# Vision network: deformable sampling, linear attention, binary convolution, non-local attention

A Trainium2 kernel in Tile, and a series of changes to it. Each change is traced through the code, then its result is given.

The kernel runs four images through four layers, and `sample` does the deformable sampling over 19 blocks of up to 224 positions, in rounds of 14 positions by 9 points. In each round the Pool queue gathers table rows into `g`, TensorE multiplies them by the `wm` weights that VectorE built in `weigh`, and the sums land in a quarter of the `acc` bank. ScalarE then copies a quarter to `at`, TensorE transposes it into `dp`, ScalarE spreads it into `dT`, and `project`, `add` and `finish` complete a block. The dictionary `later` files each of these last calls, from `moved` to `finish`, under the round in which it is to be issued, and `beside` weaves other generators' steps between rounds. Instructions on the engines named in `ordered` keep that order, while semaphores and slot waits are added from the tiles that each instruction touches.

## The inputs

The reference program's inputs, by name, type and shape:

~~~text
x: float32 [4, 256, 64, 64]
L0_conv_conv_w: float32 [256, 256]
L0_conv_bn1_g: float32 [256]
L0_conv_bn1_b: float32 [256]
L0_conv_bn1_m: float32 [256]
L0_conv_bn1_v: float32 [256]
L0_conv_dw_w: float32 [256, 1, 3, 3]
L0_conv_dw_b: float32 [256]
L0_conv_dwbn_g: float32 [256]
L0_conv_dwbn_b: float32 [256]
L0_conv_dwbn_m: float32 [256]
L0_conv_dwbn_v: float32 [256]
L0_conv_off_w: float32 [72, 256]
L0_conv_off_b: float32 [72]
L0_conv_mask_w: float32 [36, 256]
L0_conv_mask_b: float32 [36]
L0_conv_inproj_w: float32 [256, 256]
L0_conv_inproj_b: float32 [256]
L0_conv_outproj_w: float32 [256, 256]
L0_conv_outproj_b: float32 [256]
L0_conv_bn2_g: float32 [256]
L0_conv_bn2_b: float32 [256]
L0_conv_bn2_m: float32 [256]
L0_conv_bn2_v: float32 [256]
L0_conv_se_down_w: float32 [64, 256]
L0_conv_se_down_b: float32 [64]
L0_conv_se_up_w: float32 [256, 64]
L0_conv_se_up_b: float32 [256]
L0_conv_fc1_w: float32 [1024, 256]
L0_conv_fc1_b: float32 [1024]
L0_conv_fc2_w: float32 [256, 1024]
L0_conv_fc2_b: float32 [256]
L1_conv_qkv_w: float32 [768, 256, 1, 1]
L1_conv_qkv_bn_scale: float32 [768]
L1_conv_qkv_bn_bias: float32 [768]
L1_conv_agg_dw_w: float32 [768, 1, 5, 5]
L1_conv_agg_dw_b: float32 [768]
L1_conv_agg_pw_w: float32 [768, 1, 1, 1]
L1_conv_agg_pw_b: float32 [768]
L1_conv_proj_w: float32 [256, 512, 1, 1]
L1_conv_proj_bn_scale: float32 [256]
L1_conv_proj_bn_bias: float32 [256]
L2_conv_weights: float32 [589824, 1]
L3_conv_theta_w: float32 [128, 256]
L3_conv_theta_b: float32 [128]
L3_conv_phi_w: float32 [128, 256]
L3_conv_phi_b: float32 [128]
L3_conv_g_w: float32 [128, 256]
L3_conv_g_b: float32 [128]
L3_conv_wz_w: float32 [256, 128]
L3_conv_wz_b: float32 [256]
~~~

## The kernel

This version passes the check below. Parts that the changes do not touch are left out, as marked.

~~~python
from contextlib import ExitStack
from functools import partial
from itertools import cycle
import concourse.bass as bass
import concourse.tile as tile
from concourse import mybir
from concourse.masks import make_identity
F32 = mybir.dt.float32
I32 = mybir.dt.int32
AF = mybir.ActivationFunctionType
ALU = mybir.AluOpType
AX = mybir.AxisListType
PSUM = bass.MemoryType.PSUM
DRAM = bass.MemoryType.DRAM
P = 128
N, C, H, W = 4, 256, 64, 64
HW = H * W
KT = C // P
NB = HW // 512
NT = HW // P
G, PT = 4, 9
Q = G * PT
CT = 8
NCH = NT // CT
RP, WR, BR = 14, 4, 16
MOVED, TURNED, SPREAD, PROJECTED = 2, 4, 6, 7
RS, BP = RP * PT, RP * BR
BLOCKS = [(p0, min(BP, HW - p0)) for p0 in range(0, HW, BP)]
OB = 16
TY, TX = H + 2, W + 3
LEADS = 12, 14, 16, 18
SLOPE = 0.01
CONVOLVE, OFFSETS, BINARY = NB * 9 + 26, 60, 62
FEED = NB * 40 + 8
LINEAR, LAST = 930, 620
STEPS = 900
CONV, SECOND = NB * 22.5 + 11, 555
EPS_BN = 1e-5
EPS_GN = 1e-5
EPS_ATT = 1e-5
VEC = {}
# ... lines 42 to 51 left out
NVEC = _at
ROWS = {"inproj_b": (0, C), "offmask_b": (C, 3 * Q), "g_b": (C + 3 * Q, P)}
NROWS = C + 3 * Q + P
CON = {"bd": (0, P), "oh": (P, 16), "bx": (P + 16, Q), "by": (P + 16 + Q, CT * Q),
       "gi": (P + 16 + Q + CT * Q, Q), "sel": (P + 16 + 2 * Q + CT * Q, 4 * P),
       "own": (P + 16 + 2 * Q + CT * Q + 4 * P, OB)}
NCON = P + 16 + 2 * Q + CT * Q + 4 * P + OB
class Net:
    def __init__(self, ctx, tc, a, out):
        self.tc, self.nc, self.a, self.out, self.kept = tc, tc.nc, a, out, []
        e = ctx.enter_context
        self.cp = e(tc.tile_pool(name="const", bufs=1, side="left"))
        self.ps1 = e(tc.tile_pool(name="ps1", bufs=1, space=PSUM))
        self.mm = e(tc.tile_pool(name="mm", bufs=3, space=PSUM))
        self.banks, self.alone = cycle(["mm"]), False
        self.dp = e(tc.tile_pool(name="scratch", bufs=1, space=DRAM))
    def ps(self, name="ps"):
        tag = next(self.banks)
        return (self.mm if tag == "mm" else self.ps1).tile([P, 512], F32, name=name, tag=tag)
    def long(self):
        return self.ps1.tile([P, 512], F32, name="ps", tag=next(self.idle)) if self.alone else self.ps()
    def rsqrt(self, pool, v, eps, cols, name):
        nc = self.nc
        ve = pool.tile([P, cols], F32, name=name + "_ve")
        nc.vector.tensor_scalar(ve, v, eps, None, ALU.add)
        r = pool.tile([P, cols], F32, name=name + "_r")
        nc.scalar.activation(r, ve, AF.Sqrt)
        nc.vector.reciprocal(r, r)
        t = pool.tile([P, cols], F32, name=name + "_t")
# ... lines 81 to 83 left out
        nc.vector.tensor_tensor(r, r, t, ALU.mult)
        return r
    def stats(self, st, x, b):
        for k in range(KT):
            self.nc.vector.bn_stats(st[:, k, b, :], x[:, k])
    def groupnorm(self, pool, st, name):
        nc = self.nc
        mv = pool.tile([P, KT, 2], F32, name=name + "_mv")
# ... lines 92 to 96 left out
        mg = pool.tile([P, KT], F32, name=name + "_mg")
        nc.vector.tensor_copy(mg, pg[:, 0:KT])
        d = pool.tile([P, KT], F32, name=name + "_d")
# ... lines 100 to 106 left out
        bi = pool.tile([P, KT], F32, name=name + "_bi")
        nc.vector.scalar_tensor_tensor(bi, mg, -1.0, sc, ALU.mult, ALU.mult)
        yield 4
        return sc, bi
    def folded(self, pool, out, w, sc, bi, name):
        nc = self.nc
        n = w.shape[2] // P
        ps = self.ps(name + "_pb")
        for m in range(n):
            for k in range(KT):
                nc.tensor.matmul(ps[:, m:m + 1], w[:, k, m * P:(m + 1) * P], bi[:, k:k + 1], start=k == 0, stop=k == KT - 1)
        add = pool.tile([P, n], F32, name=name + "_add")
        nc.vector.tensor_copy(add, ps[:, 0:n])
        for k in range(KT):
            nc.scalar.activation(out[:, k], w[:, k], AF.Identity, scale=sc[:, k:k + 1])
        return add
    def block(self, pool, src, b, name, **more):
        t = pool.tile([P, KT, 512], F32, name=name, **more)
        self.nc.sync.dma_start(t, src[:, :, b * 512:(b + 1) * 512])
        return t
    def vec(self, name, i=0, n=1):
        at = VEC[name][0] + i
        return self.v[:, at:at + n]
    def con(self, name):
        at, n = CON[name]
        return self.cn[:, at:at + n]
    def row(self, name):
        at, n = ROWS[name]
        return self.rows[:, at:at + n]
    def depthwise(self, acc, src, w, k, rows, cols, r0, bias=None, step=lambda cost: cost, out=None):
        nc = self.nc
        for t in range(k * k):
            s = src[:, r0 + t // k:r0 + t // k + rows, t % k:t % k + cols]
            wt = w[:, t:t + 1]
            if t:
                to = acc if out is None or t < k * k - 1 else out
                nc.vector.scalar_tensor_tensor(to, s, wt, acc, ALU.mult, ALU.add)
            elif bias is not None:
                nc.vector.tensor_scalar(acc, s, wt, bias, ALU.mult, ALU.add)
            else:
                nc.vector.tensor_scalar(acc, s, wt, None, ALU.mult)
            if self.alone or t % 3 == 2 or t == k * k - 1:
                yield step(1.3 if self.alone else 3.9)
    def products(self, pool, acc, src, w, k, rows, cols, r0, bias, step):
        nc = self.nc
        for t in range(k * k):
            s = src[:, r0 + t // k:r0 + t // k + rows, t % k:t % k + cols]
            if t:
                m = pool.tile([P, rows, cols], F32, name="m", tag="product", bufs=3)
                nc.scalar.activation(m, s, AF.Copy, scale=w[:, t:t + 1])
                nc.gpsimd.tensor_tensor(acc, acc, m, ALU.add)
            else:
                nc.scalar.activation(acc, s, AF.Identity, bias=bias, scale=w[:, t:t + 1])
            yield step(0.5)
    def setup(self):
        nc, cp, a = self.nc, self.cp, self.a
        self.v = cp.tile([P, NVEC], F32, name="vec")
        nc.sync.dma_start(self.v, a["vec"])
        self.cn = cp.tile([P, NCON], F32, name="con")
        nc.sync.dma_start(self.cn, a["con"])
        self.rows = cp.tile([P, NROWS], F32, name="rows")
        nc.sync.dma_start(self.rows, a["rows"])
        self.ow = cp.tile([P, G, C], F32, name="ow")
        nc.sync.dma_start(self.ow, a["outproj_wT"])
        self.ident = cp.tile([P, P], F32, name="ident")
        make_identity(nc, self.ident)
        self.ones = cp.tile([P, P], F32, name="ones")
        nc.vector.memset(self.ones, 1.0)
        self.bd8 = cp.tile([P, P], F32, name="bd8")
# ... lines 176 to 178 left out
        sh = cp.tile([P, 6], F32, name="bn_sh")
# ... lines 180 to 189 left out
        self.low1 = cp.tile([P, 8], F32, name="low1")
        nc.vector.tensor_scalar(self.low1, self.vec("fc1_b", n=8), SLOPE, None, ALU.mult)
        self.b5 = cp.tile([P, 6], F32, name="b5")
        nc.vector.tensor_tensor(self.b5, self.vec("agg_dw_b", n=6), self.vec("agg_pw_w", n=6), ALU.mult)
        nc.vector.tensor_tensor(self.b5, self.b5, self.vec("agg_pw_b", n=6), ALU.add)
        self.zero = cp.tile([P, TX * 2], F32, name="zero")
        nc.vector.memset(self.zero, 0.0)
        dt = self.dp.tile
        im = range(N)
        self.tab = [dt([G, TY, TX, 2, 64], F32, name=f"tab{n}") for n in im]
# ... lines 200 to 206 left out
    def binarise(self):
        nc = self.nc
        parts = [(k, slice(t, t + 3)) for k in range(KT) for t in range(0, 9, 3)]
        with self.tc.tile_pool(name="bin", bufs=1, side="left") as sp, \
                self.tc.tile_pool(name="bin2", bufs=2, side="left") as bp:
            def real(part):
                k, t = part
                w = bp.tile([P, 3, C], F32, name="w")
                nc.sync.dma_start(w, self.a["w2T"][:, k, t])
                return w
            sums = sp.tile([P, 6, C], F32, name="sums")
            for i, part in enumerate(parts):
                w = real(part)
                yield 1
                t = bp.tile([P, 3, C], F32, name="t")
# ... lines 222 to 227 left out
            scale = sp.tile([P, C], F32, name="scale")
            nc.scalar.activation(scale, ps[:, 0:C], AF.Copy, scale=1.0 / (C * 9))
            yield 2
            for part in parts:
                w = real(part)
                yield 1
                t = bp.tile([P, 3, C], F32, name="t")
                s = bp.tile([P, 3, C], F32, name="s")
# ... lines 236 to 243 left out
                u = bp.tile([P, 4, C], F32, name="u")
# ... lines 245 to 252 left out
    def weights(self, pool):
        nc = self.nc
        w = {}
        for key, name, n in (("cw", "conv_wT", C), ("iw", "inproj_wT", C), ("mw", "offmask_wT", 3 * Q)):
            w[key] = pool.tile([P, KT, n], F32, name=key)
            nc.sync.dma_start(w[key], self.a[name])
        ps = self.ps()
        for m in range(KT):
            dg = pool.tile([P, P], F32, name=f"dg{m}")
# ... lines 262 to 266 left out
    def convolve(self, n, w, sp, bp, pads, used):
        nc, a = self.nc, self.a
        src = a["x"][n].rearrange("(k p) s -> p k s", p=P)
        st = sp.tile([P, KT, NB, 6], F32, name="st")
# ... lines 271 to 278 left out
        cw = sp.tile([P, KT, C], F32, name="cwf")
        sh = self.folded(sp, cw, w["cw"], sc, bi, "g0")
        nc.vector.tensor_tensor(sh, sh, self.sh[:, 0:KT], ALU.add)
        low = sp.tile([P, KT], F32, name="low")
# ... lines 283 to 295 left out
        rw = lambda v: v.rearrange("p (r w) -> p r w", w=W)
        later, now = {}, 0
        def after(lag, f, *args):
            later.setdefault(now + lag, []).append(partial(f, *args))
        def write(to, v):
            if n:
                nc.sync.dma_start(to, v)
            else:
                self.kept.append((to, v))
        def convolved(b, x, yb, m):
            ps = self.ps1.tile([P, 512], F32, name="cv", tag="vk")
            for k in range(KT):
                nc.tensor.matmul(ps, cw[:, k, m * P:(m + 1) * P], x[:, k], start=k == 0, stop=k == KT - 1)
            t = bp.tile([P, 512], F32, name="lk")
            after(1, lambda: nc.scalar.activation(t, ps, AF.Identity, bias=low[:, m:m + 1], scale=SLOPE))
            after(1, lambda: nc.vector.scalar_tensor_tensor(yb[:, m], ps, sh[:, m:m + 1], t, ALU.add, ALU.max))
            after(2, spread, b, yb, m)
        def spread(b, yb, m):
            self.spread({c: p[:, m] for c, p in own.items()}, rw(yb[:, m]), b, 1)
            if m:
                write(self.y_d[n][:, :, b * 512:(b + 1) * 512], yb)
                c, h = divmod(b, 2)
                for ready in [c - 1] * (b > 0 and not h) + [c] * (b == NB - 1):
                    pads.append((n, ready, own.pop(ready)))
        def projected(b, x, yb, xo, j2):
            ps = self.ps().rearrange("p (r o) -> p r o", o=C)
            for r in range(2):
                for h in range(2):
                    at = (4 * h + 2 * j2 + r) * W
                    for k in range(KT):
                        nc.tensor.matmul(ps[64 * h:64 * h + 64, r], yb[:, k, at:at + W], w["iw"][:, k], start=k == 0, stop=k == KT - 1)
            after(1, added, b, x, yb, xo, j2, ps)
        def added(b, x, yb, xo, j2, ps):
            gc = lambda v: v.rearrange("p r (g c) -> p r g c", g=G)
            nc.vector.tensor_tensor(xo[:, :, 2 * j2:2 * j2 + 2].rearrange("p g r c -> p r g c"), gc(ps),
                                    gc(self.row("inproj_b").unsqueeze(1).to_broadcast([P, 2, C])), ALU.add)
            nc.vector.scalar_tensor_tensor(x[:, j2], yb[:, j2], self.vec("fc2_b", j2), x[:, j2], ALU.add, ALU.add)
            if not j2:
                return
            for h in range(2):
                v = xo[64 * h:64 * h + 64]
# ... lines 337 to 343 left out
        def steps():
            last = None
            for b in range(NB + 1):
                if b < NB:
                    x = xs[b]
                    yb = bp.tile([P, KT, 512], F32, name="yc", bufs=3)
                for m in range(KT):
                    if b < NB:
                        if not m and (not b or b % 2 and b // 2 + 1 < NCH):
                            need[now + 1] = (b + 1) // 2
                        convolved(b, x, yb, m)
                    yield 2
                    if last:
                        if not m:
                            xo = bp.tile([P, G, 4, 64], F32, name="xo")
# ... lines 359 to 362 left out
        for cost in steps():
            yield cost
            now += 1
            if now in need:
                while len(own) + len(pads) - len(used) > 2:
                    yield 0
                own[need[now]] = new(need[now])
            for f in later.pop(now, ()):
                f()
    def shifts(self, first, last, mw, bp, pads, used):
        for i in range(first, last):
            while i >= len(pads):
                yield 0
            yield from self.offsets(*pads[i], mw, bp, used)
    def padded(self, pool, k, rows, pad, c, name="pad", **more):
        t = pool.tile([P, k, rows, W + 2 * pad], F32, name=name, **more)
        edges = [t[:, :, :, 0:pad], t[:, :, :, W + pad:]]
        edges += [t[:, :, 0:pad, pad:W + pad]] * (c == 0) + [t[:, :, rows - pad:, pad:W + pad]] * (c == NCH - 1)
        for v in edges:
            self.nc.vector.memset(v, 0.0)
        return t
    def spread(self, pads, v, b, pad, first=None):
        nc = self.nc
        c, h = divmod(b, 2)
        own = pads[c][:, pad + 8 * h:pad + 8 * h + 8, pad:W + pad]
        if first:
            first(own)
        else:
            nc.scalar.copy(own, v)
        if h and c + 1 < NCH:
            nc.scalar.copy(pads[c + 1][:, 0:pad, pad:W + pad], (own if first else v)[:, 8 - pad:8])
        if c and not h:
            nc.scalar.copy(pads[c - 1][:, 16 + pad:, pad:W + pad], (own if first else v)[:, 0:pad])
    def offsets(self, n, c, y, mw, bp, used):
        nc = self.nc
        t = bp.tile([P, KT, 1024], F32, name="t", bufs=1)
        for k in range(KT):
            acc = self.ps1.tile([P, 16, W], F32, name="agg", tag="agg")
            yield from self.depthwise(acc, y[:, k], self.w3[:, k], 3, 16, W, 0, bias=self.sh[:, 2 + k:3 + k])
            yield 2
            nc.scalar.activation(t[:, k], acc.rearrange("p r w -> p (r w)"), AF.Identity, scale=SLOPE)
            yield 2
            nc.vector.tensor_tensor(t[:, k], acc.rearrange("p r w -> p (r w)"), t[:, k], ALU.max)
            yield 3
        used.append(c)
        off = bp.tile([P, CT, 2 * Q], F32, name="off")
        ml = bp.tile([P, CT, Q], F32, name="ml")
        for h in range(2):
            ps = self.ps().rearrange("p (j o) -> p j o", o=P)
            for j in range(4):
                at = (4 * h + j) * P
                for k in range(KT):
                    nc.tensor.matmul(ps[:, j, 0:3 * Q], t[:, k, at:at + P], mw[:, k], start=k == 0, stop=k == KT - 1)
            ob = self.row("offmask_b").unsqueeze(1).to_broadcast([P, 4, 3 * Q])
            nc.vector.tensor_tensor(off[:, 4 * h:4 * h + 4], ps[:, :, 0:2 * Q], ob[:, :, 0:2 * Q], ALU.add)
# ... lines 418 to 420 left out
    def coordinates(self, bp, n, c, off, ml):
        nc = self.nc
        M = CT * Q
        loc = bp.tile([P, 2, M], F32, name="loc")
# ... lines 425 to 428 left out
        nc.vector.scalar_tensor_tensor(tq(loc[:, 1]), o4[:, :, :, 1], float(2 * CT * c), tq(self.con("by")), ALU.add, ALU.add)
        nc.vector.tensor_scalar(loc, loc, -1.0, float(W), ALU.max, ALU.min)
        li = bp.tile([P, 2, M], I32, name="li")
        nc.vector.tensor_copy(li, loc)
        f0 = bp.tile([P, 2, M], F32, name="f0")
        nc.vector.tensor_copy(f0, li)
        gt = bp.tile([P, 2, M], F32, name="gt")
# ... lines 436 to 440 left out
        t1 = bp.tile([P, M], F32, name="t1")
        nc.vector.scalar_tensor_tensor(t1, f0[:, 1], float(TX), f0[:, 0], ALU.mult, ALU.add)
        sd = bp.tile([P, CT, PT, G * 5], F32, name="sd")
# ... lines 444 to 449 left out
        mx = bp.tile([P, CT * G], F32, name="mx")
        bc = lambda v: v.unsqueeze(2).to_broadcast([P, CT * G, PT])
        nc.vector.tensor_reduce(mx, mg, AX.X, ALU.max)
        nc.vector.tensor_tensor(mg, mg, bc(mx), ALU.subtract)
        nc.scalar.activation(mg, mg, AF.Exp)
# ... lines 455 to 461 left out
        for xt, wx in ((0, w0[:, 0]), (1, loc[:, 0])):
            ax = bp.tile([P, M], F32, name="ax")
# ... lines 464 to 470 left out
    def sample(self, n, ssum):
        nc, sp = self.nc, self.sp
        table = self.tab[n].rearrange("g y x s c -> (g y x) (s c)")
        blocks, images, at, dp, dT, po, later = {}, {}, {}, {}, {}, {}, {}
        def quarters(name):
            t = self.ps1.tile([P, 4, P], F32, name=name, tag=name)
            return cycle([t[:, i] for i in range(4)])
        accs, dps = quarters("acc"), quarters("dp")
        def load(b):
            p0, np_ = BLOCKS[b]
            whole, part = np_ // RP, np_ % RP
            nr = whole + (part > 0)
            sl = sp.tile([P, BR, G * 5], F32, name="sl")
            rows = self.s_d[n][p0 * PT:p0 * PT + nr * RS, :].rearrange("(r p) f -> p r f", p=RS)
            more = self.s_d[n][p0 * PT + RS:p0 * PT + (nr + 1) * RS, :].rearrange("(r p) f -> p r f", p=RS)
            nc.sync.dma_start(sl[0:RS, 0:nr], rows)
            nc.sync.dma_start(sl[RS:P, 0:nr], more[0:P - RS])
            rounds = [(r, RP) for r in range(whole)] + [(whole, part)] * (part > 0)
            blocks[b] = sl, rounds
        def weigh(b, r):
            sl, rounds = blocks[b]
            nu = min(WR, len(rounds) - r)
            wm = self.gp.tile([P, WR, 4 * G, OB], F32, name="wm")
            sh = [P, nu, 4 * G, OB]
            nc.vector.tensor_tensor(
                wm[:, 0:nu], self.con("own").unsqueeze(1).unsqueeze(1).to_broadcast(sh),
                sl[:, r:r + nu, G:].unsqueeze(3).to_broadcast(sh), ALU.mult)
            return wm
        def gathered(sl, wm, acc, r):
            r4 = r % WR
            g = self.gp.tile([P, G, 256], F32, name="g", bufs=7)
            for i in range(G):
                nc.gpsimd.indirect_dma_start(
                    out=g[:, i, :], out_offset=None, in_=table,
                    in_offset=bass.IndirectOffsetOnAxis(ap=sl.bitcast(I32)[:, r, i:i + 1], axis=0))
            for x in range(2):
                for i in range(G):
                    nc.tensor.matmul(acc[32 * i:32 * i + 32, :], wm[:, r4, 4 * i + 2 * x:4 * i + 2 * x + 2, :],
                                     g[:, i, x * P:(x + 1) * P], start=x == 0, stop=x == 1)
        def moved(acc, u):
            at[u] = sp.tile([P, P], F32, name="at", bufs=3)
            nc.scalar.copy(at[u], acc)
        def turned(u):
            t = next(dps)
            nc.tensor.transpose(t, at.pop(u), self.ident)
            dp[u] = t.rearrange("p (g s o) -> p g s o", g=G, s=2)
        def spread(b, r, m, u):
            if b not in dT:
                p0, np_ = BLOCKS[b]
                dT[b] = sp.tile([P, G, BP], F32, name="dT", bufs=1)
                images[b] = sp.tile([P, KT, BP], F32, name="yb")
                nc.sync.dma_start(images[b][:, :, 0:np_], self.y_d[n][:, :, p0:p0 + np_])
            for s in range(2):
                hs = slice(64 * s, 64 * s + 64)
                nc.scalar.copy(dT[b][hs, :, RP * r:RP * r + m], dp[u][hs, :, s, 0:m])
        def project(b, m):
            np_ = BLOCKS[b][1]
            po[m] = self.ps("po")
            for k in range(G):
                nc.tensor.matmul(po[m][:, 0:np_], self.ow[:, k, m * P:(m + 1) * P], dT[b][:, k, 0:np_], start=k == 0, stop=k == G - 1)
        def add(b, m):
            ym = images[b][:, m, 0:BLOCKS[b][1]]
            nc.vector.tensor_tensor(ym, po[m][:, 0:BLOCKS[b][1]], ym, ALU.add)
        def finish(b, m):
            p0, np_ = BLOCKS[b]
            ym = images[b][:, m, 0:np_]
            nc.scalar.activation(ym, ym, AF.Identity, bias=self.sh[:, 4 + m:5 + m],
                                 scale=self.inv[:, 4 + m:5 + m], accum_out=ssum[:, m, b:b + 1])
            if m == KT - 1:
                nc.sync.dma_start(self.x2_d[n][:, :, p0:p0 + np_], images[b][:, :, 0:np_])
        load(0)
        order = [(b, r) for b, (_, np_) in enumerate(BLOCKS) for r in range(-(-np_ // RP))]
        wm = weigh(0, 0)
        for i, (b, r) in enumerate(order):
            for f in later.pop(i, ()):
                f()
            sl, rounds = blocks[b]
            acc = next(accs)
            gathered(sl, wm, acc, r)
            if r == 0 and b + 1 < len(BLOCKS):
                load(b + 1)
            ends = r + 1 == len(rounds)
            if r % WR == 0:
                if r + WR < len(rounds):
                    nxt = weigh(b, r + WR)
                elif b + 1 < len(BLOCKS):
                    nxt = weigh(b + 1, 0)
            todo = [(MOVED, partial(moved, acc, i)), (TURNED, partial(turned, i)), (SPREAD + max(0, KT - r), partial(spread, b, *rounds[r], i))]
            if ends:
                todo += [(PROJECTED + m + j, partial(f, b, m)) for m in range(KT) for j, f in enumerate((project, add, finish))]
            for j, f in todo:
                later.setdefault(i + j, []).append(f)
            if r % WR == WR - 1 or ends:
                wm = nxt
            yield 1
        for i in sorted(later):
            for f in later[i]:
                f()
    def feedforward(self, n, ssum, st):
        nc, tc, a = self.nc, self.tc, self.a
        with tc.tile_pool(name=f"fa{n}", bufs=1, side="right") as sp, \
                tc.tile_pool(name=f"fb{n}", bufs=2, side="right") as bp:
            f1 = sp.tile([P, KT, 4 * C], F32, name="f1")
            nc.sync.dma_start(f1, a["fc1_wT"])
            f2 = sp.tile([P, 4 * KT, C], F32, name="f2")
            nc.sync.dma_start(f2, a["fc2_wT"])
            sd = sp.tile([P, KT, 64], F32, name="sd")
            nc.sync.dma_start(sd, a["se_down_wT"])
            su = sp.tile([64, C], F32, name="su")
            nc.sync.dma_start(su, a["se_up_wT"])
            mean = sp.tile([P, KT], F32, name="mean")
# ... lines 582 to 586 left out
            dn = sp.tile([64, 1], F32, name="dn")
            nc.scalar.activation(dn, ps[0:64, 0:1], AF.Relu, bias=self.vec("se_down_b")[0:64])
            yield 2
            ex = sp.tile([P, KT], F32, name="ex")
# ... lines 591 to 598 left out
            def leave():
                if waits:
                    waits.pop()()
            def hidden(hm, m, ps, t):
                nc.vector.scalar_tensor_tensor(hm[:, m], ps, self.vec("fc1_b", m), t, ALU.add, ALU.max)
            def total(b, m, ps, xy):
                nc.vector.tensor_tensor(xy[:, m], xy[:, m], ps, ALU.add)
                if m == KT - 1:
                    self.stats(st, xy, b)
                    nc.sync.dma_start(self.x3_d[n][:, :, b * 512:(b + 1) * 512], xy)
            for b in range(NB):
                x2 = self.block(bp, self.x2_d[n], b, "x2f")
                xy = self.block(bp, self.xy_d[n], b, "xyf")
                hm = bp.tile([P, 4 * KT, 512], F32, name="hm", bufs=1)
                for m in range(4 * KT):
# ... lines 614 to 616 left out
                    t = bp.tile([P, 512], F32, name="lk")
                    nc.scalar.activation(t, ps, AF.Identity, bias=self.low1[:, m:m + 1], scale=SLOPE)
                    leave()
                    waits.append(partial(hidden, hm, m, ps, t))
                    yield 2.5
                leave()
                for m in range(KT):
                    ps = self.ps()
                    for k in range(4 * KT):
                        nc.tensor.matmul(ps, f2[:, k, m * P:(m + 1) * P], hm[:, k], start=k == 0, stop=k == 4 * KT - 1)
                        if k % 4 == 3:
                            leave()
                            yield 5
                    waits.append(partial(total, b, m, ps, xy))
            leave()
    def layer1(self, n, st, st2):
# ... lines 633 to 635 left out
        with tc.tile_pool(name=f"la{n}", bufs=1, side="right") as sp, \
                tc.tile_pool(name=f"lb{n}", bufs=2, side="right") as bp:
            qw = sp.tile([P, KT, 3 * C], F32, name="qw")
            nc.sync.dma_start(qw, a["qkv_wT"])
            pw = sp.tile([P, 4, C], F32, name="pw")
# ... lines 641 to 646 left out
            ln = sp.tile([P, 4, P], F32, name="ln")
            ld = sp.tile([P, 4, 2, 32], F32, name="ld")
            nc.vector.memset(ld, 0.0)
            later, count, aside = [], 0, None
            room = lambda bufs, more=1: bufs + more * self.alone
            def step(cost, chains=False):
                nonlocal count
                count += chains
                if later and (not self.alone or count % 2 or not chains):
                    later.pop(0)()
                if chains:
                    if count % 8 == 6 if self.alone else count in LEADS:
                        next(made, None)
                    if count % 2 and aside:
                        next(aside, None)
                return cost
            sums = self.ps1.tile([P, 2, 2, P], F32, name="vk", tag="vk")
            ks = [sp.tile([P, 2, NB], F32, name=f"ks{t}") for t in range(2)]
            ready = []
            def rows():
                for t, tiles in enumerate(((2, 4), (3, 5), (0, 1))):
                    new = lambda c: [self.padded(bp, 1, 20, 2, c, f"pad{i}", bufs=room(3, 2)) for i in range(2)]
                    pads = {0: new(0)}
                    for b in range(NB):
                        c, h = divmod(b, 2)
                        x = self.block(bp, self.x3_d[n], b, "xr")
                        if h and c + 1 < NCH:
                            pads[c + 1] = new(c + 1)
                        got = []
                        for i, m in enumerate(tiles):
# ... lines 677 to 681 left out
                            if t < 2:
                                v = bp.tile([P, 512], F32, name="v", tag=f"v{i}")
                                added = {} if i else {"accum_out": ks[t][:, 0, b:b + 1]}
                                nc.scalar.activation(v, ps, AF.Relu, **bn, **added)
                                self.spread(dst, rw(v), b, 2)
                                got.append(v)
                            else:
                                self.spread(dst, None, b, 2, lambda own: nc.scalar.activation(own, rw(ps), AF.Relu, **bn))
                            if i:
                                if got:
                                    outer(t, 0, *got, t == 0 and b == 0, False)
                                for j in [c - 1] * (b > 0 and not h) + [c] * (b == NB - 1):
                                    ready.append((t, tiles, j, [p[:, 0] for p in pads.pop(j)]))
                            yield
            def aggregate(pd, i, name, done, relu=True, **more):
                acc = self.ps1.tile([P, 16, W], F32, name="agg", tag="agg")
                out = bp.tile([P, 16, W], F32, name=name, tag="ag", bufs=3)
                yield from self.depthwise(acc, pd, self.w5[:, i], 5, 16, W, 0, bias=self.b5[:, i:i + 1],
                                          step=lambda cost: step(cost, True), out=out)
                end(out, done, relu, **more)
            def products(pd, i, name, done, relu=True, **more):
                out = bp.tile([P, 16, W], F32, name=name, tag="av2", bufs=3)
                yield from self.products(bp, out, pd, self.w5[:, i], 5, 16, W, 0, self.b5[:, i:i + 1], lambda cost: cost)
                end(out, done, relu, **more)
            def end(out, done, relu, **more):
                if relu:
                    later.append(lambda: nc.scalar.activation(out, out, AF.Relu, **more))
                done(out)
            def outer(t, kind, kv, vv, first, last):
                at = [slice(i, i + 256) for i in range(0, kv.shape[1], 256)]
                kts = []
                def turned(cs):
                    pt = self.ps("pt").rearrange("p (s j c) -> p s j c", s=2, j=2)
                    for j in range(2):
                        nc.tensor.transpose(pt[:, 0, j], kv[:, cs][:, j * P:(j + 1) * P], self.ident)
                        nc.tensor.transpose(pt[:, 1, j], vv[:, cs][:, j * P:(j + 1) * P], self.ident)
                    kts.append(bp.tile([P, 2, 2, P], F32, name="kt", tag="kt", bufs=4))
                    nc.scalar.copy(kts[-1], pt)
                def added(i):
                    for j in range(2):
                        nc.tensor.matmul(sums[:, t, kind], kts[i][:, 0, j], kts[i][:, 1, j],
                                         start=first and i + j == 0, stop=last and i + 1 == len(at) and j == 1,
                                         skip_group_check=True)
                def both(i):
                    if i < len(at):
                        turned(at[i])
                    if i:
                        added(i - 1)
                later.extend(partial(both, i) for i in range(len(at) + 1))
            def summed(t):
                for kind in range(2):
                    j = 2 * kind + t
                    nc.vector.tensor_tensor(ln[:, j], sums[:, t, kind], self.con("bd"), ALU.mult)
                    kk = sp.tile([P, 1], F32, name=f"kk{j}")
                    nc.vector.tensor_reduce(kk, ks[t][:, kind, 0:(NB, NCH)[kind]], AX.X, ALU.add)
                    for h in range(2):
                        nc.vector.tensor_scalar(ld[:, j, h, 16 * h:16 * h + 16], self.con("oh"), kk, None, ALU.mult)
            def output(c, qp, aq):
                qh = [[q[:, 2 + 8 * h:10 + 8 * h, 2:W + 2] for q in qp] + [v[:, 8 * h:8 * h + 8, :] for v in aq] for h in range(2)]
                rd, xv, ot = [], [], {}
                def dens():
                    pd = self.ps("den")
                    for h in range(2):
                        for j in range(4):
                            nc.tensor.matmul(pd[32 * j:32 * j + 32], ld[:, j, h], qh[h][j], start=h == 0, stop=h == 1)
                    rd.append(bp.tile([P, 512], F32, name="rd", tag="v1"))
                    nc.vector.tensor_scalar(rd[0], pd, EPS_ATT, None, ALU.add)
                    nc.vector.reciprocal(rd[0], rd[0])
                def head(h, j):
                    if not j:
                        xv.append(self.block(bp, self.x3_d[n], 2 * c + h, "xq", bufs=1))
                    pn = self.ps("num")
                    nc.tensor.matmul(pn, ln[:, j], qh[h][j], start=True, stop=True)
                    hs, i = slice(64 * (j // 2), 64 * (j // 2) + 64), 2 * h + j % 2
                    pb = self.ps("rden")
                    nc.tensor.matmul(pb, self.con("sel")[hs, i * P:(i + 1) * P], rd[0][hs], start=True, stop=True)
                    ot[h, j] = bp.tile([P, 512], F32, name="ot", tag="kt", bufs=4)
                    nc.scalar.copy(ot[h, j], pn)
                    nc.vector.tensor_tensor(ot[h, j], ot[h, j], pb, ALU.mult)
                def proj(h, m):
                    b, x = 2 * c + h, xv[h]
                    ps = self.ps()
                    for j in range(4):
                        nc.tensor.matmul(ps, pw[:, j, m * P:(m + 1) * P], ot[h, j], start=j == 0, stop=j == 3)
                    r = bp.tile([P, 512], F32, name="pr", tag="v0")
                    nc.scalar.activation(r, ps, AF.Relu, bias=self.vec("proj_b", m), scale=self.vec("proj_s", m))
                    nc.vector.tensor_tensor(x[:, m], x[:, m], r, ALU.add)
                    if m == KT - 1:
                        self.stats(st2, x, b)
                        nc.sync.dma_start(self.x4_d[n][:, :, b * 512:(b + 1) * 512], x)
# ... lines 772 to 781 left out
                    def done(i, v, t=t, c=c, pd=pd, got=got):
                        got[i] = v
                        if len(got) < 2:
                            return
                        if t == 2:
                            return output(c, pd, [got[0], got[1]])
                        outer(t, 1, fl(got[0]), fl(got[1]), False, c == NCH - 1)
                        if c == NCH - 1:
                            later.append(partial(summed, t))
# ... lines 791 to 799 left out
            def chain():
                while not (args := next(every)):
                    yield step(3)
                return args
# ... lines 804 to 820 left out
    def layer2(self, n, st, st3, side="left"):
        nc, tc = self.nc, self.tc
        with tc.tile_pool(name=f"ca{n}", bufs=1, side=side) as sp, \
                tc.tile_pool(name=f"cb{n}", bufs=2, side=side) as bp:
            w = sp.tile([P, KT, 3, 4, C], F32, name="w2")
# ... lines 826 to 828 left out
            def normed(b):
                lo, hi = max(8 * b - 1, 0), min(8 * b + 9, H)
                xp = bp.tile([P, KT, 10, W + 2], F32, name="xp", bufs=1)
                for v in [xp[:, :, :, 0:1], xp[:, :, :, W + 1:]] + [xp[:, :, 0:1, 1:W + 1]] * (b == 0) \
                        + [xp[:, :, 9:10, 1:W + 1]] * (b == NB - 1):
                    nc.vector.memset(v, 0.0)
                for k in range(KT):
                    v = xp[:, k, lo - 8 * b + 1:hi - 8 * b + 1, 1:W + 1]
                    nc.sync.dma_start(v, self.x4_d[n][:, k, lo * W:hi * W].rearrange("p (r w) -> p r w", w=W))
                    nc.scalar.activation(v, v, AF.Identity, bias=bi[:, k:k + 1], scale=sc[:, k:k + 1])
                d = xp.rearrange("p k r (x d) -> p k r x d", d=2)
                return [d[:, :, :, c // 2:c // 2 + W // 2, c % 2] for c in range(4)]
            def parts(d):
                v = bp.tile([P, 4, KT, 10, W // 2], F32, name="xd")
                add(v[:, 0], d[0], d[2], ALU.subtract)
                add(v[:, 1], d[1], d[3], ALU.subtract)
                yield
                add(v[:, 2], d[1], d[2])
                add(v[:, 3], d[2], d[1], ALU.subtract)
                yield v
            def leave(b, m, half, ps, xv):
                y = xv[:, m].rearrange("p (q d) -> p d q", d=2)
                if not half:
                    nc.vector.tensor_tensor(y, y, ps, ALU.add)
                    return
                nc.vector.tensor_tensor(y, y, ps[:, 0:1].to_broadcast([P, 2, 256]), ALU.add)
                nc.vector.tensor_tensor(y[:, 0], y[:, 0], ps[:, 1], ALU.add)
                nc.vector.tensor_tensor(y[:, 1], y[:, 1], ps[:, 1], ALU.subtract)
                if m == KT - 1:
                    self.stats(st3, xv, b)
                    nc.sync.dma_start(self.x5_d[n][:, :, b * 512:(b + 1) * 512], xv)
# ... lines 860 to 883 left out
    def layer3(self, n, st, wide=False):
        nc, tc, a = self.nc, self.tc, self.a
        M = HW // 4
        with tc.tile_pool(name=f"na{n}", bufs=1, side="left") as sp, \
                tc.tile_pool(name=f"nb{n}", bufs=2, side="left") as bp:
            tw = sp.tile([P, KT, P], F32, name="tw")
            nc.sync.dma_start(tw, a["theta_wT"])
            fw = sp.tile([P, KT, P], F32, name="fw")
            nc.sync.dma_start(fw, a["phi_wT"])
            gw = sp.tile([P, KT, P], F32, name="gw")
            nc.sync.dma_start(gw, a["g_wT"])
            ww = sp.tile([P, C], F32, name="ww")
            nc.sync.dma_start(ww, a["wz_wT"])
            sc, bi = yield from self.groupnorm(sp, st, "g3")
            sc1 = sp.tile([P, KT], F32, name="sc1")
            nc.vector.tensor_scalar(sc1, sc, 1.0, None, ALU.add)
            bi1 = sp.tile([P, KT], F32, name="bi1")
            nc.vector.tensor_tensor(bi1, bi, self.vec("wz_b", n=2), ALU.add)
            bb = sp.tile([P, KT, P], F32, name="bb")
# ... lines 903 to 906 left out
            gb = sp.tile([P, P], F32, name="gb")
# ... lines 908 to 915 left out
            th = sp.tile([P, HW], F32, name="th")
            ph = sp.tile([P, M], F32, name="ph")
            gt = sp.tile([P, 8, P], F32, name="gt")
            def first(b):
# ... lines 920 to 924 left out
                m1 = bp.tile([P, KT, 256], F32, name="m1", tag="pe")
# ... lines 926 to 928 left out
                xq = bp.tile([P, KT, P], F32, name="xq", tag="m2")
# ... lines 930 to 932 left out
            def then(b, xq):
                ps = self.ps()
                for k in range(KT):
                    nc.tensor.matmul(ps[:, 0:P], fw[:, k], xq[:, k], start=k == 0, stop=k == KT - 1)
                for k in range(KT):
                    nc.tensor.matmul(ps[:, P:2 * P], xq[:, k], gw[:, k], start=k == 0, stop=k == KT - 1)
                nc.scalar.activation(ph[:, b * P:(b + 1) * P], ps[:, 0:P], AF.Identity, bias=fb)
                nc.vector.tensor_tensor(gt[:, b], ps[:, P:2 * P], gb, ALU.add)
# ... lines 941 to 948 left out
            for b in range(NB):
                m2 = bp.tile([P, 512], F32, name="m2")
                for j in range(4):
                    if not wide:
                        s = [self.ps("s") for _ in range(2)]
                    elif j % 2:
                        s = self.ps1.tile([P, 2, 512], F32, name="s", tag="agg")
                        s = [s[:, i] for i in range(2)]
                    else:
                        s = [self.ps1.tile([P, 512], F32, name="s", tag=tag) for tag in ("acc", "dp")]
                    mx = bp.tile([P, 3], F32, name="mx3")
# ... lines 960 to 964 left out
                    pe = bp.tile([P, M], F32, name="pe")
                    den = bp.tile([P, 3], F32, name="den3")
# ... lines 967 to 971 left out
                    pT = bp.tile([P, 8, P], F32, name="pT")
# ... lines 973 to 990 left out
    def run(self):
        self.setup()
        tile = lambda name, shape: self.cp.tile(shape, F32, name=name)
# ... lines 994 to 999 left out
        def second(n):
            yield from conv(n)
            yield from pooled(n)
        def beside(steps, number, *works):
            spent, open_ = [0] * len(works), set(range(len(works)))
            def advance(share):
                for j in sorted(open_):
                    work, total, lo, hi = works[j]
                    while j in open_ and lo <= share and spent[j] < total * (share - lo) / (hi - lo) or share >= hi:
                        cost = next(work, None)
                        if cost is None:
                            open_.discard(j)
                        if not cost:
                            break
                        spent[j] += cost
# ... lines 1015 to 1019 left out
        E = mybir.EngineType
        ordered = lambda: self.tc.manual_schedule(engines={E.PE, E.DVE, E.Activation, E.Pool})
        behind = lambda n: [(feed(n), FEED, 0, 0.2), (linear(n), LINEAR, 0.2, 1)]
        with self.tc.tile_pool(name="gather", bufs=2, side="left") as self.gp, \
                self.tc.tile_pool(name="samp", bufs=2, side="left") as self.sp:
            with self.tc.tile_pool(name="pw", bufs=1, side="right") as wp, \
                    self.tc.tile_pool(name="pa", bufs=1, side="right") as sp, \
                    self.tc.tile_pool(name="pb", bufs=2, side="right") as bp:
# ... lines 1028 to 1046 left out
def build(tc, a, out):
    with ExitStack() as ctx:
        Net(ctx, tc, a, out).run()
def arrays(x, **w):
# ... lines 1051 to 1053 left out
    def lhsT(m):
        o, i = m.shape
        return asc(m.T.reshape(i // P, P, o).transpose(1, 0, 2))
    def cols(v):
        return v.reshape(-1, P).T
# ... lines 1059 to 1089 left out
    return {
# ... lines 1091 to 1097 left out
        "outproj_wT": asc(np.tile(w[l0 + "outproj_w"].T.reshape(G, 64, C).transpose(1, 0, 2), (2, 1, 1))),
# ... lines 1099 to 1110 left out
def kernel(**inputs):
# ... lines 1112 to 1116 left out
    a = {k: nc.dram_tensor(f"in_{k}", v.shape, mybir.dt.from_np(v.dtype), kind="ExternalInput").ap()
         for k, v in sent.items()}
    out = nc.dram_tensor("out", (N, C, HW), F32, kind="ExternalOutput").ap()
# ... lines 1120 to 1124 left out
~~~

## The check

Each version is built for the chip and then run in the instruction-level simulator with its race detector on. The run must end, and the outputs must be finite and agree with the reference within bounds. A version can fail by a data race (a PSUM bank conflict among them), a semaphore race, a deadlock, NaN or inf, wrong values, a read of memory that it has not written, or a refusal by the build. The simulator fills memory that was never written with NaN and refuses most reads of bytes that still belong to an earlier tile. Tile gives a tile its slot at its first write; tiles of one tag take their slots in the order in which the code first writes them, while other ready work may be reordered; a deadlock over slots is found when the kernel is built.

## Change 1, to the kernel above

~~~diff
--- before.py
+++ after.py
@@ -22,8 +22,7 @@
 Q = G * PT
 CT = 8
 NCH = NT // CT
-RP, WR, BR = 14, 4, 16
-MOVED, TURNED, SPREAD, PROJECTED = 2, 4, 6, 7
+RP, WR, UR, BR = 14, 4, 2, 16
 RS, BP = RP * PT, RP * BR
 BLOCKS = [(p0, min(BP, HW - p0)) for p0 in range(0, HW, BP)]
 OB = 16
@@ -471,11 +470,9 @@
     def sample(self, n, ssum):
         nc, sp = self.nc, self.sp
         table = self.tab[n].rearrange("g y x s c -> (g y x) (s c)")
-        blocks, images, at, dp, dT, po, later = {}, {}, {}, {}, {}, {}, {}
-        def quarters(name):
-            t = self.ps1.tile([P, 4, P], F32, name=name, tag=name)
-            return cycle([t[:, i] for i in range(4)])
-        accs, dps = quarters("acc"), quarters("dp")
+        blocks, images, dT, po, later = {}, {}, {}, {}, {}
+        banks = [self.ps1.tile([P, 2, UR, G, 2, OB], F32, name=tag, tag=tag) for tag in ("acc", "dp")]
+        accs = cycle([t[:, i] for i in range(2) for t in banks])
         def load(b):
             p0, np_ = BLOCKS[b]
             whole, part = np_ // RP, np_ % RP
@@ -497,32 +494,31 @@
                 sl[:, r:r + nu, G:].unsqueeze(3).to_broadcast(sh), ALU.mult)
             return wm
         def gathered(sl, wm, acc, r):
-            r4 = r % WR
+            r4, acc = r % WR, acc[:, r % UR]
             g = self.gp.tile([P, G, 256], F32, name="g", bufs=7)
             for i in range(G):
                 nc.gpsimd.indirect_dma_start(
                     out=g[:, i, :], out_offset=None, in_=table,
                     in_offset=bass.IndirectOffsetOnAxis(ap=sl.bitcast(I32)[:, r, i:i + 1], axis=0))
-            for x in range(2):
-                for i in range(G):
-                    nc.tensor.matmul(acc[32 * i:32 * i + 32, :], wm[:, r4, 4 * i + 2 * x:4 * i + 2 * x + 2, :],
-                                     g[:, i, x * P:(x + 1) * P], start=x == 0, stop=x == 1)
-        def moved(acc, u):
-            at[u] = sp.tile([P, P], F32, name="at", bufs=3)
-            nc.scalar.copy(at[u], acc)
-        def turned(u):
-            t = next(dps)
-            nc.tensor.transpose(t, at.pop(u), self.ident)
-            dp[u] = t.rearrange("p (g s o) -> p g s o", g=G, s=2)
-        def spread(b, r, m, u):
+            for i in range(G):
+                for x in range(2):
+                    nc.tensor.matmul(acc[:, i], g[:, i, x * P:(x + 1) * P],
+                                     wm[:, r4, 4 * i + 2 * x:4 * i + 2 * x + 2, :], start=x == 0, stop=x == 1)
+        def spread(acc, unit, b):
             if b not in dT:
                 p0, np_ = BLOCKS[b]
                 dT[b] = sp.tile([P, G, BP], F32, name="dT", bufs=1)
                 images[b] = sp.tile([P, KT, BP], F32, name="yb")
                 nc.sync.dma_start(images[b][:, :, 0:np_], self.y_d[n][:, :, p0:p0 + np_])
-            for s in range(2):
-                hs = slice(64 * s, 64 * s + 64)
-                nc.scalar.copy(dT[b][hs, :, RP * r:RP * r + m], dp[u][hs, :, s, 0:m])
+            full = sum(1 for _, m in unit if m == RP)
+            for v0, v1, m in ((0, full, RP), (full, len(unit), unit[-1][1])):
+                for s in range(2):
+                    if v0 < v1:
+                        hs = slice(64 * s, 64 * s + 64)
+                        q0 = RP * (unit[0][0] + v0)
+                        nc.scalar.copy(
+                            dT[b][hs, :, q0:q0 + m * (v1 - v0)].rearrange("p g (v o) -> p g v o", o=m),
+                            acc[hs, v0:v1, :, s, 0:m].rearrange("p v g o -> p g v o"))
         def project(b, m):
             np_ = BLOCKS[b][1]
             po[m] = self.ps("po")
@@ -545,7 +541,8 @@
             for f in later.pop(i, ()):
                 f()
             sl, rounds = blocks[b]
-            acc = next(accs)
+            if r % UR == 0:
+                acc = next(accs)
             gathered(sl, wm, acc, r)
             if r == 0 and b + 1 < len(BLOCKS):
                 load(b + 1)
@@ -555,11 +552,13 @@
                     nxt = weigh(b, r + WR)
                 elif b + 1 < len(BLOCKS):
                     nxt = weigh(b + 1, 0)
-            todo = [(MOVED, partial(moved, acc, i)), (TURNED, partial(turned, i)), (SPREAD + max(0, KT - r), partial(spread, b, *rounds[r], i))]
-            if ends:
-                todo += [(PROJECTED + m + j, partial(f, b, m)) for m in range(KT) for j, f in enumerate((project, add, finish))]
-            for j, f in todo:
-                later.setdefault(i + j, []).append(f)
+            if r % UR == UR - 1 or ends:
+                unit = rounds[r - r % UR:r + 1]
+                todo = [(i + 3 + (r < UR), partial(spread, acc, unit, b))]
+                if ends:
+                    todo += [(i + 4 + m + j, partial(f, b, m)) for m in range(KT) for j, f in enumerate((project, add, finish))]
+                for j, f in todo:
+                    later.setdefault(j, []).append(f)
             if r % WR == WR - 1 or ends:
                 wm = nxt
             yield 1
~~~

The sampling matmuls now take `g` as the stationary operand and `wm` as the moving one, so `acc` comes out already turned, and `spread` copies two rounds at a time straight from it. Two things are to be checked: whether each `start` matmul leaves intact every sum in its bank still to be added to, and whether `spread` first writes the next block's `dT` only after both `project` calls read the old one.

For one `i`, `acc[:, i]` is 128 partitions by 2 × 16 = 32 columns, because `acc` was first narrowed by `acc[:, r % UR]`, and the moving slice of `wm` has the same 32. `for x in range(2)` is the inner loop, so the `start=x == 0` matmul is followed at once by the adding one on the same columns. The Trainium skill's PSUM page says that a first matmul clears the written-bits, not the data, of its whole 2 KiB bank on the quadrants it writes, here all four. No pair is open when the next pair clears bits, and finished sums stay readable.

Let e be a block's last round. Its last `spread` is filed under e + 3 and its `project` calls under e + 4 and e + 5. The next block's first unit ends at round e + 2 with `r` = 1, so its `spread` is filed under e + 2 + 3 + 1 = e + 6. The single `dT` slot changes hands after both readers are queued. A half of a bank returns after eight rounds, and its `spread` comes at most five rounds after its first.

Verdict: it passes the check.

Result: the version passed the check.

## Change 2, on top of change 1

~~~diff
--- before.py
+++ after.py
@@ -470,9 +470,11 @@
     def sample(self, n, ssum):
         nc, sp = self.nc, self.sp
         table = self.tab[n].rearrange("g y x s c -> (g y x) (s c)")
-        blocks, images, dT, po, later = {}, {}, {}, {}, {}
-        banks = [self.ps1.tile([P, 2, UR, G, 2, OB], F32, name=tag, tag=tag) for tag in ("acc", "dp")]
-        accs = cycle([t[:, i] for i in range(2) for t in banks])
+        blocks, images, at, dp, dT, po, held, later = {}, {}, {}, {}, {}, {}, {}, {}
+        def halves(name):
+            t = self.ps1.tile([P, 2, 256], F32, name=name, tag=name)
+            return cycle([t[:, 0], t[:, 1]])
+        accs, dps = halves("acc"), halves("dp")
         def load(b):
             p0, np_ = BLOCKS[b]
             whole, part = np_ // RP, np_ % RP
@@ -493,18 +495,30 @@
                 wm[:, 0:nu], self.con("own").unsqueeze(1).unsqueeze(1).to_broadcast(sh),
                 sl[:, r:r + nu, G:].unsqueeze(3).to_broadcast(sh), ALU.mult)
             return wm
-        def gathered(sl, wm, acc, r):
-            r4, acc = r % WR, acc[:, r % UR]
-            g = self.gp.tile([P, G, 256], F32, name="g", bufs=7)
+        def gathered(sl, r):
+            g = self.gp.tile([P, G, 256], F32, name="g", bufs=4)
             for i in range(G):
                 nc.gpsimd.indirect_dma_start(
                     out=g[:, i, :], out_offset=None, in_=table,
                     in_offset=bass.IndirectOffsetOnAxis(ap=sl.bitcast(I32)[:, r, i:i + 1], axis=0))
-            for i in range(G):
-                for x in range(2):
-                    nc.tensor.matmul(acc[:, i], g[:, i, x * P:(x + 1) * P],
-                                     wm[:, r4, 4 * i + 2 * x:4 * i + 2 * x + 2, :], start=x == 0, stop=x == 1)
-        def spread(acc, unit, b):
+            return g
+        def copied(g, i):
+            held[i] = self.gp.tile([P, G, 256], F32, name="gc", bufs=3)
+            nc.scalar.copy(held[i], g)
+        def weighted(wm, acc, r, i):
+            r4, acc, g = r % WR, acc[:, r % UR * P:(r % UR + 1) * P], held.pop(i)
+            for x in range(2):
+                for i in range(G):
+                    nc.tensor.matmul(acc[32 * i:32 * i + 32, :], wm[:, r4, 4 * i + 2 * x:4 * i + 2 * x + 2, :],
+                                     g[:, i, x * P:(x + 1) * P], start=x == 0, stop=x == 1)
+        def moved(acc, nu, u):
+            at[u] = sp.tile([P, UR, P], F32, name="at")
+            nc.scalar.copy(at[u].rearrange("p v c -> p (v c)")[:, 0:nu * P], acc[:, 0:nu * P])
+        def turned(nu, u):
+            dp[u] = next(dps).rearrange("p (v g s o) -> p v g s o", v=UR, g=G, s=2)
+            for v in range(nu):
+                nc.tensor.transpose(dp[u][:, v].rearrange("p g s o -> p (g s o)"), at[u][:, v], self.ident)
+        def spread(unit, b, u):
             if b not in dT:
                 p0, np_ = BLOCKS[b]
                 dT[b] = sp.tile([P, G, BP], F32, name="dT", bufs=1)
@@ -518,7 +532,7 @@
                         q0 = RP * (unit[0][0] + v0)
                         nc.scalar.copy(
                             dT[b][hs, :, q0:q0 + m * (v1 - v0)].rearrange("p g (v o) -> p g v o", o=m),
-                            acc[hs, v0:v1, :, s, 0:m].rearrange("p v g o -> p g v o"))
+                            dp[u][hs, v0:v1, :, s, 0:m].rearrange("p v g o -> p g v o"))
         def project(b, m):
             np_ = BLOCKS[b][1]
             po[m] = self.ps("po")
@@ -543,7 +557,9 @@
             sl, rounds = blocks[b]
             if r % UR == 0:
                 acc = next(accs)
-            gathered(sl, wm, acc, r)
+            g = gathered(sl, r)
+            for j, f in ((1, partial(copied, g, i)), (2, partial(weighted, wm, acc, r, i))):
+                later.setdefault(i + j, []).append(f)
             if r == 0 and b + 1 < len(BLOCKS):
                 load(b + 1)
             ends = r + 1 == len(rounds)
@@ -554,9 +570,10 @@
                     nxt = weigh(b + 1, 0)
             if r % UR == UR - 1 or ends:
                 unit = rounds[r - r % UR:r + 1]
-                todo = [(i + 3 + (r < UR), partial(spread, acc, unit, b))]
+                todo = [partial(moved, acc, len(unit), i), partial(turned, len(unit), i), partial(spread, unit, b, i)]
+                todo = [(i + 3 + j + (j == 2 and r < UR), f) for j, f in enumerate(todo)]
                 if ends:
-                    todo += [(i + 4 + m + j, partial(f, b, m)) for m in range(KT) for j, f in enumerate((project, add, finish))]
+                    todo += [(i + 6 + m + j, partial(f, b, m)) for m in range(KT) for j, f in enumerate((project, add, finish))]
                 for j, f in todo:
                     later.setdefault(j, []).append(f)
             if r % WR == WR - 1 or ends:
~~~

Gathered rows are now copied by `copied` into `gc` and multiplied two rounds later by `weighted`, and each two-round unit passes through `moved`, `turned` and `spread`. Two things are to be checked: whether each half of `acc` is emptied by `moved` before a later unit's matmuls write it, and whether `weigh` can take a `wm` slot without waiting for `weighted` calls that stand later in the ordered queues.

`halves("acc")` gives two halves, one per unit. For a unit in rounds i and i + 1, `weighted` is filed under i + 2 and i + 3, and `moved` under i + 4. The half returns with rounds i + 4 and i + 5, whose first `weighted` is under i + 6, so it is emptied first.

`wm` has two slots. In a round i with `r` = 4, `weigh(b, r + WR)` on VectorE needs the slot read by rounds i - 4 to i - 1. The `weighted` of round i - 1 is filed under i + 1, so VectorE stops until TensorE reaches it.

Between those rounds `beside` issues steps of `convolve`. `convolved` fills the only `vk` slot; its VectorE reader, writing `yb[:, m]`, is queued one step later, and in a step with `now in need` when `convolve` resumes past `while len(own) + len(pads) - len(used) > 2:`, which holds it over rounds of `sample`. With `weigh` in that gap, the reader stands behind it. The next `convolved` matmul, ahead of `weighted` on TensorE, needs `vk`. So `weigh` waits for `weighted`, `weighted` for that matmul, the matmul for the reader, and the reader for `weigh`.

Verdict: it deadlocks.

Result: the version deadlocked.

~~~text
DeadlockException: Deadlock detected!
Tile yb_3385 (needed by I-3386, InstDMACopy from kernel.py::526) is waiting for a slot of tag 'yb' (without tag= or offset=, a tile's tag is its name) of pool 'samp' (bufs=2); all of that tag's slots are held by yb_2208, yb_2826.
Tile sl_3197 (needed by I-3198, InstDMACopy from kernel.py::485) is waiting for a slot of tag 'sl' (without tag= or offset=, a tile's tag is its name) of pool 'samp' (bufs=2); all of that tag's slots are held by sl_1948, sl_2574.
Tile x_4428 (needed by I-4429, InstDMACopy from kernel.py::124) is waiting for a slot of tag 'x' (without tag= or offset=, a tile's tag is its name) of pool 'pb' (bufs=8); all of that tag's slots are held by x_1045, x_1081, x_1140, x_4332, x_4388, x_894, x_951, x_981.
[cut]
~~~

## Change 3, on top of change 1

~~~diff
--- before.py
+++ after.py
@@ -470,9 +470,11 @@
     def sample(self, n, ssum):
         nc, sp = self.nc, self.sp
         table = self.tab[n].rearrange("g y x s c -> (g y x) (s c)")
-        blocks, images, dT, po, later = {}, {}, {}, {}, {}
-        banks = [self.ps1.tile([P, 2, UR, G, 2, OB], F32, name=tag, tag=tag) for tag in ("acc", "dp")]
-        accs = cycle([t[:, i] for i in range(2) for t in banks])
+        blocks, images, at, dp, dT, po, held, later = {}, {}, {}, {}, {}, {}, {}, {}
+        def halves(name):
+            t = self.ps1.tile([P, 2, 256], F32, name=name, tag=name)
+            return cycle([t[:, 0], t[:, 1]])
+        accs, dps = halves("acc"), halves("dp")
         def load(b):
             p0, np_ = BLOCKS[b]
             whole, part = np_ // RP, np_ % RP
@@ -493,18 +495,30 @@
                 wm[:, 0:nu], self.con("own").unsqueeze(1).unsqueeze(1).to_broadcast(sh),
                 sl[:, r:r + nu, G:].unsqueeze(3).to_broadcast(sh), ALU.mult)
             return wm
-        def gathered(sl, wm, acc, r):
-            r4, acc = r % WR, acc[:, r % UR]
-            g = self.gp.tile([P, G, 256], F32, name="g", bufs=7)
+        def gathered(sl, r):
+            g = self.gp.tile([P, G, 256], F32, name="g", bufs=4)
             for i in range(G):
                 nc.gpsimd.indirect_dma_start(
                     out=g[:, i, :], out_offset=None, in_=table,
                     in_offset=bass.IndirectOffsetOnAxis(ap=sl.bitcast(I32)[:, r, i:i + 1], axis=0))
-            for i in range(G):
-                for x in range(2):
-                    nc.tensor.matmul(acc[:, i], g[:, i, x * P:(x + 1) * P],
-                                     wm[:, r4, 4 * i + 2 * x:4 * i + 2 * x + 2, :], start=x == 0, stop=x == 1)
-        def spread(acc, unit, b):
+            return g
+        def copied(g, i):
+            held[i] = self.gp.tile([P, G, 256], F32, name="gc", bufs=3)
+            nc.scalar.copy(held[i], g)
+        def weighted(wm, acc, r, i):
+            r4, acc, g = r % WR, acc[:, r % UR * P:(r % UR + 1) * P], held.pop(i)
+            for x in range(2):
+                for i in range(G):
+                    nc.tensor.matmul(acc[32 * i:32 * i + 32, :], wm[:, r4, 4 * i + 2 * x:4 * i + 2 * x + 2, :],
+                                     g[:, i, x * P:(x + 1) * P], start=x == 0, stop=x == 1)
+        def moved(acc, nu, u):
+            at[u] = sp.tile([P, UR, P], F32, name="at")
+            nc.scalar.copy(at[u].rearrange("p v c -> p (v c)")[:, 0:nu * P], acc[:, 0:nu * P])
+        def turned(nu, u):
+            dp[u] = next(dps).rearrange("p (v g s o) -> p v g s o", v=UR, g=G, s=2)
+            for v in range(nu):
+                nc.tensor.transpose(dp[u][:, v].rearrange("p g s o -> p (g s o)"), at[u][:, v], self.ident)
+        def spread(unit, b, u):
             if b not in dT:
                 p0, np_ = BLOCKS[b]
                 dT[b] = sp.tile([P, G, BP], F32, name="dT", bufs=1)
@@ -518,7 +532,7 @@
                         q0 = RP * (unit[0][0] + v0)
                         nc.scalar.copy(
                             dT[b][hs, :, q0:q0 + m * (v1 - v0)].rearrange("p g (v o) -> p g v o", o=m),
-                            acc[hs, v0:v1, :, s, 0:m].rearrange("p v g o -> p g v o"))
+                            dp[u][hs, v0:v1, :, s, 0:m].rearrange("p v g o -> p g v o"))
         def project(b, m):
             np_ = BLOCKS[b][1]
             po[m] = self.ps("po")
@@ -543,20 +557,23 @@
             sl, rounds = blocks[b]
             if r % UR == 0:
                 acc = next(accs)
-            gathered(sl, wm, acc, r)
+            g = gathered(sl, r)
+            for j, f in ((1, partial(copied, g, i)), (2, partial(weighted, wm, acc, r, i))):
+                later.setdefault(i + j, []).append(f)
             if r == 0 and b + 1 < len(BLOCKS):
                 load(b + 1)
             ends = r + 1 == len(rounds)
-            if r % WR == 0:
-                if r + WR < len(rounds):
-                    nxt = weigh(b, r + WR)
+            if r % WR == 2:
+                if r + 2 < len(rounds):
+                    nxt = weigh(b, r + 2)
                 elif b + 1 < len(BLOCKS):
                     nxt = weigh(b + 1, 0)
             if r % UR == UR - 1 or ends:
                 unit = rounds[r - r % UR:r + 1]
-                todo = [(i + 3 + (r < UR), partial(spread, acc, unit, b))]
+                todo = [partial(moved, acc, len(unit), i), partial(turned, len(unit), i), partial(spread, unit, b, i)]
+                todo = [(i + 3 + j + (j == 2 and r < UR) * (7 - 5), f) for j, f in enumerate(todo)]
                 if ends:
-                    todo += [(i + 4 + m + j, partial(f, b, m)) for m in range(KT) for j, f in enumerate((project, add, finish))]
+                    todo += [(i + 7 + m + j, partial(f, b, m)) for m in range(KT) for j, f in enumerate((project, add, finish))]
                 for j, f in todo:
                     later.setdefault(j, []).append(f)
             if r % WR == WR - 1 or ends:
~~~

Gathered rows are copied into `gc` and multiplied two rounds later, units pass through `moved`, `turned` and `spread`, and `weigh` now runs at `r % WR == 2`. Two things are to be checked: whether every `weighted` call on the older `wm` is issued before `weigh` needs its slot, and whether both `project` calls of a block precede the next block's first `spread` into `dT`.

`wm` has two slots, and a `wm` serves the four rounds r0 to r0 + 3. `weighted` for a round is filed two rounds after it, so the older `wm`, of rounds r0 - 4 to r0 - 1, has its last call under r0 + 1. `if r % WR == 2:` places `weigh` in round r0 + 2, one round behind that call. At `r` = 14 it prepares the next block, whose `sl` was loaded at `r` = 0; the new `wm` is first bound at r0 + 4. For that slot VectorE waits only for matmuls that are already queued.

Let e be a block's last round. Its last `spread` is under e + 5, and the `project` calls are under e + 7 and e + 8. The next block's first unit ends at e + 2 with `r` = 1, where `(7 - 5)` adds two: 2 + 3 + 2 + 2 gives e + 9. So `dT`, with `bufs=1`, passes on after both reads are queued.

That delayed `spread` reads a `dp` half filled by `turned` under e + 6. In a full block the half is next written by the unit ending at e + 6, under e + 10, after the read; in the last block, of five rounds, by the unit ending at e + 5, under e + 9 but filed behind the read.

Verdict: it passes the check.

Result: the version passed the check.

## Change 4, on top of change 1

~~~diff
--- before.py
+++ after.py
@@ -541,8 +541,7 @@
             for f in later.pop(i, ()):
                 f()
             sl, rounds = blocks[b]
-            if r % UR == 0:
-                acc = next(accs)
+            acc = next(accs)
             gathered(sl, wm, acc, r)
             if r == 0 and b + 1 < len(BLOCKS):
                 load(b + 1)
~~~

The call `acc = next(accs)` now runs in every round instead of only at the first round of each unit. Two things are to be checked: whether the `acc` handed to `spread` holds the sums of every round in its unit, and whether no part of `acc` that `spread` has yet to read is written again as `accs` comes round.

`accs` cycles through half 0 of `acc`, half 0 of `dp`, half 1 of `acc` and half 1 of `dp`, and `gathered` writes only `acc[:, r % UR]` of the half it is handed. Round 0 writes index 0 in half 0 of `acc`; round 1 writes index 1 in half 0 of `dp`. The unit closes in round 1, so `partial(spread, acc, unit, b)` binds the `dp` half. Both rounds have m = 14, `full` is 2, and `acc[hs, v0:v1, :, s, 0:m]` reads indices 0 and 1 there. Even rounds always fall to `acc` and odd ones to `dp`, so no matmul writes index 0 of either `dp` half.

Round 5 returns to half 0 of `dp`. The `spread` of rounds 0 and 1 is filed under 1 + 3 + 1 = 5, and `later.pop(i, ())` runs ahead of `gathered`, so the read is queued before the rewrite. The unit of rounds 2 and 3 spreads in round 6, ahead of round 7.

The order holds but the contents do not: the first `spread` copies unwritten `dp` columns, 64 partitions at a time. On a chip these would be stale values in `dT`, and the even round's sums of each two-round unit would be lost.

Verdict: it reads memory that it has not written, or goes out of bounds.

Result: the version read memory that it had not written, or went out of bounds.

~~~text
RuntimeError: Attempt to read data for psum tensor dp_799 (id: 42) accessed memory that's partially uninitialized
~~~

## Change 5, on top of change 3

~~~diff
--- before.py
+++ after.py
@@ -470,7 +470,7 @@
     def sample(self, n, ssum):
         nc, sp = self.nc, self.sp
         table = self.tab[n].rearrange("g y x s c -> (g y x) (s c)")
-        blocks, images, at, dp, dT, po, held, later = {}, {}, {}, {}, {}, {}, {}, {}
+        blocks, images, at, dp, dT, po, later = {}, {}, {}, {}, {}, {}, {}
         def halves(name):
             t = self.ps1.tile([P, 2, 256], F32, name=name, tag=name)
             return cycle([t[:, 0], t[:, 1]])
@@ -495,18 +495,13 @@
                 wm[:, 0:nu], self.con("own").unsqueeze(1).unsqueeze(1).to_broadcast(sh),
                 sl[:, r:r + nu, G:].unsqueeze(3).to_broadcast(sh), ALU.mult)
             return wm
-        def gathered(sl, r):
-            g = self.gp.tile([P, G, 256], F32, name="g", bufs=4)
+        def gathered(sl, wm, acc, r):
+            r4, acc = r % WR, acc[:, r % UR * P:(r % UR + 1) * P]
+            g = self.gp.tile([P, G, 256], F32, name="g", bufs=7)
             for i in range(G):
                 nc.gpsimd.indirect_dma_start(
                     out=g[:, i, :], out_offset=None, in_=table,
                     in_offset=bass.IndirectOffsetOnAxis(ap=sl.bitcast(I32)[:, r, i:i + 1], axis=0))
-            return g
-        def copied(g, i):
-            held[i] = self.gp.tile([P, G, 256], F32, name="gc", bufs=3)
-            nc.scalar.copy(held[i], g)
-        def weighted(wm, acc, r, i):
-            r4, acc, g = r % WR, acc[:, r % UR * P:(r % UR + 1) * P], held.pop(i)
             for x in range(2):
                 for i in range(G):
                     nc.tensor.matmul(acc[32 * i:32 * i + 32, :], wm[:, r4, 4 * i + 2 * x:4 * i + 2 * x + 2, :],
@@ -557,23 +552,21 @@
             sl, rounds = blocks[b]
             if r % UR == 0:
                 acc = next(accs)
-            g = gathered(sl, r)
-            for j, f in ((1, partial(copied, g, i)), (2, partial(weighted, wm, acc, r, i))):
-                later.setdefault(i + j, []).append(f)
+            gathered(sl, wm, acc, r)
             if r == 0 and b + 1 < len(BLOCKS):
                 load(b + 1)
             ends = r + 1 == len(rounds)
-            if r % WR == 2:
-                if r + 2 < len(rounds):
-                    nxt = weigh(b, r + 2)
+            if r % WR == 0:
+                if r + WR < len(rounds):
+                    nxt = weigh(b, r + WR)
                 elif b + 1 < len(BLOCKS):
                     nxt = weigh(b + 1, 0)
             if r % UR == UR - 1 or ends:
                 unit = rounds[r - r % UR:r + 1]
                 todo = [partial(moved, acc, len(unit), i), partial(turned, len(unit), i), partial(spread, unit, b, i)]
-                todo = [(i + 3 + j + (j == 2 and r < UR) * (7 - 5), f) for j, f in enumerate(todo)]
+                todo = [(i + 1 + j + (j == 2 and r < UR), f) for j, f in enumerate(todo)]
                 if ends:
-                    todo += [(i + 7 + m + j, partial(f, b, m)) for m in range(KT) for j, f in enumerate((project, add, finish))]
+                    todo += [(i + 4 + m + j, partial(f, b, m)) for m in range(KT) for j, f in enumerate((project, add, finish))]
                 for j, f in todo:
                     later.setdefault(j, []).append(f)
             if r % WR == WR - 1 or ends:
~~~

The `gc` copy and the delayed `weighted` go away: `gathered` multiplies directly from `g`, `weigh` returns to `r % WR == 0`, and the `moved`, `turned`, `spread` and `project` steps come earlier. Two things are to be checked: whether the last matmuls on the older `wm` precede the `weigh` that needs its slot, and whether the next block's first `spread` into `dT` follows both `project` calls.

`gathered` issues its eight matmuls in the round itself, reading `g` directly. In a round i with `r % WR == 0`, the older of the two `wm` slots was read by rounds i - 4 to i - 1, so its last matmul was queued one round before. `weigh` comes after round i's own `gathered`, which reads the other slot. For that slot VectorE waits only on work already in TensorE's queue, and at `r` = 12 the load of the next block's `sl` has been queued since `r` = 0.

Let e be a block's last round. Its last `spread` is filed under e + 3, and the `project` calls under e + 4 and e + 5. The next block's first unit ends at e + 2 with `r` = 1, so its `spread` falls under e + 2 + 1 + 2 + 1 = e + 6. The one `dT` slot is asked for after both reads.

Because `acc = next(accs)` stays under `if r % UR == 0:`, both rounds of a unit fill one half, 128 columns each. A unit in rounds i and i + 1 has `moved` under i + 2, and its half is next written in round i + 4.

Verdict: it passes the check.

Result: the version passed the check.
